# A change to a kernel

A Trainium2 kernel in raw Bass. Each change is traced through the code before it is run; then its result is given, and at the end why.

## The inputs

The reference program's inputs, by name, type and shape:

~~~text
L0_attn_x_bld: float32 [8, 512, 256]
L0_attn_Wq: float32 [256, 16, 64]
L0_attn_Wkv_down: float32 [256, 64]
L0_attn_Wk_up: float32 [64, 16, 64]
L0_attn_Wv_up: float32 [64, 16, 64]
L0_attn_Wout: float32 [16, 64, 256]
L0_ffn_gate_w: float32 [256, 16]
L0_ffn_gate_b: float32 [16]
L0_ffn_shared_wg: float32 [256, 128]
L0_ffn_shared_wu: float32 [256, 128]
L0_ffn_shared_wd: float32 [128, 256]
L0_ffn_experts_wg: float32 [16, 256, 128]
L0_ffn_experts_wu: float32 [16, 256, 128]
L0_ffn_experts_wd: float32 [16, 128, 256]
L1_attn_W_DQ: float32 [128, 16]
L1_attn_W_UQ: float32 [16, 128]
L1_attn_W_DKV: float32 [256, 16]
L1_attn_W_UKV: float32 [32, 256]
L1_attn_W_QR: float32 [64, 16]
L1_attn_W_KR: float32 [64, 16]
L1_attn_W_O: float32 [16, 16]
L1_attn_q_norm_w: float32 [16]
L1_attn_k_norm_w: float32 [16]
L1_ffn_W_fc: float32 [1024, 256]
L1_ffn_W_proj: float32 [256, 1024]
~~~

## The kernel

This version passes the check below. Parts that the changes do not touch are left out, as marked.

~~~python
from contextlib import ExitStack
import numpy as np
import concourse.bass as bass
from concourse import mybir
from concourse.alu_op_type import AluOpType as ALU
F32 = mybir.dt.float32
R32 = mybir.dt.float32r
U32 = mybir.dt.uint32
I32 = mybir.dt.int32
ACT = mybir.ActivationFunctionType
AX = mybir.AxisListType
P = 128
B, L, D = 8, 512, 256
KT = D // P
TT = L // P
NT = B * TT
H = 16
LD = 64
NPAIR = H // 2
E, I = 16, 128
NW = E + 1
HD = D // H
FF = 1024
NF = FF // P
LN_EPS = 1e-5
RMS_EPS = 1.1920929e-07
MASKED = -1.0e30
QOFF = [P * i * (i + 1) // 2 for i in range(TT + 1)]
TRI = QOFF[TT]
# ... lines 30 to 35 left out
class Held:
    def __init__(self, nc, ctx, stage):
        self.nc, self.ctx, self.stage, self.sems = nc, ctx, stage, []
        ctx.callback(self.clear)
    def clear(self):
        self.nc.clear_and_free_semaphores(self.sems)
        self.nc.all_engine_barrier()
    def sb(self, name, shape, dt=F32):
        return self.ctx.enter_context(self.nc.sbuf_tensor(f"{self.stage}_{name}", shape, dt))
    def ps(self, name):
        return self.ctx.enter_context(self.nc.psum_tensor(f"{self.stage}_{name}", [P, 512], F32))
    def sem(self, name, from1=False):
        self.sems.append(self.nc.alloc_semaphore(f"{self.stage}_{name}" + ("_from1" if from1 else "")))
        return self.sems[-1]
# ... lines 50 to 56 left out
        self.C, self.ring, self.normed = C, ring, normed
        self.back = 3 if normed else 2
        self.prob, self.probT = C.probs[:, 0:4, :], C.probs[:, 4:4 + ring, :]
        self.negmax = S.sb("negmax", [P, 4, TT])
        self.rowsum, self.recip = (S.sb(n, [P, ring, TT]) for n in ("rowsum", "recip"))
        self.ps_score = [S.ps(f"ps_score{g}") for g in range(3)]
        self.ps_trans = [S.ps(f"ps_trans{g}") for g in range(2)]
        self.s_score, self.s_max, self.s_exp, self.s_recip, self.s_norm, self.s_trans, self.passed = (
            S.sem(n) for n in ("score", "max", "exp", "recip", "norm", "trans", "passed"))
        self.s_pt_act, self.s_pt_dve = S.sem("pt_act", True), S.sem("pt_dve", True)
    def scores(self, pe, n, h, product):
        for g, tiles in enumerate(SGROUP):
# ... lines 69 to 76 left out
        for g, tiles in enumerate(SGROUP):
# ... lines 78 to 153 left out
def over_batches(slot, eng, lag, ahead=1):
# ... lines 155 to 171 left out
def layer0_attention(nc, X, folded, C, A, s_const, meanwhile):
    with ExitStack() as ctx:
        S = Held(nc, ctx, "a0")
# ... lines 175 to 180 left out
        with ExitStack() as pctx:
            W = Held(nc, pctx, "a0w")
# ... lines 183 to 275 left out
                def _(pool):
                    pool.memset(C.minus_half[:], -0.5)
# ... lines 278 to 286 left out
        ps_q, ps_y, ps_kv = S.ps("ps_q"), S.ps("ps_y"), S.ps("ps_kv")
        s_xtok, s_qdma = S.sem("xtok"), [
            [S.sem(f"qdma{p}{c}") for c in range(2)] for p in range(2)]
        s_lat, s_v, s_q, s_y, s_out = S.sem("lat"), S.sem("v"), S.sem("q"), S.sem("y"), S.sem("out", True)
# ... lines 291 to 474 left out
            def _(pool):
                for b in range(B):
                    meanwhile(pool, b)
                    ln.root(pool, b)
class LayerNorm:
    def __init__(self, S, C, X, n):
        self.C, self.X, self.n = C, X, n
        self.res = S.sb("res", [P, n, D])
        self.stats, self.mv, self.rstd = S.sb("stats", [P, n, 6]), S.sb("mv", [P, n, 2]), S.sb("rstd", [P, n])
        self.s_sum, self.s_x = S.sem("ln_sum", True), S.sem("ln_x", True)
        self.s_stat, self.s_mv, self.s_var, self.s_rstd, self.passed = (
            S.sem("ln_" + k) for k in ("stat", "mv", "var", "rstd", "pass"))
        self.passed_pool = S.sem("ln_pass_pool")
# ... lines 488 to 498 left out
    def root(self, pool, b, at=0, n=None):
        n = n or self.n
        pool.wait_ge(self.s_mv, b * n + n)
        pool.sem_inc(self.passed_pool, 1)
        rstd = self.rstd[:, at:at + n]
        pool.tensor_scalar(rstd, self.mv[:, at:at + n, 1], LN_EPS, None, ALU.add).then_inc(self.s_var, 1)
        pool.wait_ge(self.s_var, b + 1)
        pool.sem_inc(self.passed_pool, 1)
        pool.tensor_tensor(rstd, rstd, self.C.minus_half[:, 0:n], ALU.pow).then_inc(self.s_rstd, 1)
    def write(self, dve, b):
        dve.wait_ge(self.s_rstd, b + 1)
        for t in range(self.n):
            dve.tensor_scalar(self.X[:, bass.ds(b * self.n + t, 1), :].rearrange("p o d -> p (o d)"),
                              self.res[:, t, :], self.mv[:, t, 0:1], self.rstd[:, t:t + 1],
                              ALU.subtract, ALU.mult).then_inc(self.s_x, 1)
NS = 80
SLOTS = NS * P
GT = 4
GL = GT * P
NG = NT // GT
# ... lines 519 to 525 left out
    def __init__(self, S, C, X):
        self.C, self.X = C, X
        self.tok = [S.sb(f"tok{j}", [P, GT, D]) for j in range(2)]
        self.xs = [S.sb(f"xs{j}", [P, KT, GL]) for j in range(2)]
        self.ps = [S.ps(f"ps_turn{k}") for k in range(KT)]
        self.s_tok, self.s_turn, self.s_xs = S.sem("tok"), S.sem("turn"), S.sem("xs")
        self.passed = S.sem("tok_pass")
# ... lines 533 to 538 left out
    def turn(self, pe, g, j):
        pe.wait_ge(self.s_tok, g + 1)
        for k in range(KT):
            if due(g * KT - KT + k + 1):
                pe.wait_ge(self.s_xs, g * KT - KT + k + 1)
            for t in range(GT):
                last = pe.transpose(self.ps[k][:, P * t:P * (t + 1)],
                                    self.tok[j][:, t, P * k:P * (k + 1)], self.C.ident[:])
            last.then_inc(self.s_turn, 1)
    def keep(self, act, g, j):
        for k in range(KT):
            act.wait_ge(self.s_turn, g * KT + k + 1)
            act.activation(self.xs[j][:, k, :], self.ps[k][:], ACT.Copy).then_inc(self.s_xs, 1)
# ... lines 552 to 559 left out
        S = Held(nc, ctx, "es")
# ... lines 561 to 565 left out
        self.before = S.sb("before", [P, P])
        self.thr = S.sb("thr", [P, 32])
        self.lower = S.sb("lower", [P, E, E])
        self.cols, self.token = S.sb("cols", [P, P]), S.sb("token", [P, NT])
        self.s_w, self.s_small = S.sem("w"), S.sem("small")
        self.rows = nc.dram_tensor("token_rows", (NT * P, D), F32).ap()
        self.Y = nc.dram_tensor("slot_out", (SLOTS, D), F32).ap()
# ... lines 573 to 593 left out
def route_and_share(nc, X, base, slot, weight, tile_expert, source, z, s_z, C, ES):
    with ExitStack() as ctx:
        S = Held(nc, ctx, "mr")
        bias, iota, tiota, before, thr, lower = (
            ES.bias, ES.iota, ES.tiota, ES.before, ES.thr, ES.lower)
        wgu, wd = ES.shared_gu, ES.shared_d
        ones = S.sb("ones", [P, P])
        xs = C.probs[:].rearrange("p r t -> p (r t)")[:, 0:KT * NT * P].rearrange("p (k t) -> p k t", k=KT)
# ... lines 602 to 606 left out
        count = S.sb("count", [P, NT, E])
        ahead, pair_sum = S.sb("ahead", [P, NT + 1, E]), S.sb("pair_sum", [P, 2, E])
        pos = S.sb("pos", [P, NT, E])
        prod = S.sb("prod", [P, E, E])
        tiles, first, after = S.sb("tiles", [P, E]), S.sb("first", [P, E]), S.sb("after", [P, E])
# ... lines 612 to 621 left out
        hid = [S.sb(f"hid{j}", [I, GL]) for j in range(2)]
        sig = [gact[j][0:E, :] for j in range(2)]
        ps_turn = [S.ps(f"ps_turn{k}") for k in range(KT)]
# ... lines 625 to 627 left out
        s_turn, s_xs, s_gate, s_sig, s_back = (S.sem(n) for n in ("turn", "xs", "gate", "sig", "back"))
        s_ones, s_v, s_count, s_rank, s_slot = (S.sem(n) for n in ("ones", "v", "count", "rank", "slot"))
        s_gu, s_silu, s_lin, s_hid, s_hid_late, s_down, s_kept = (
            S.sem(n) for n in ("gu", "silu", "lin", "hid", "hid_late", "down", "kept"))
        s_rows, s_within, s_row_hot, s_hit, s_tile_hot, s_inv, s_source = (
            S.sem(n) for n in ("rows", "within", "row_hot", "hit", "tile_hot", "inv", "source"))
# ... lines 634 to 655 left out
        with nc.Block() as blk:
            @blk.sync
            def _(sp):
                rows = ES.rows.rearrange("(t p) d -> p t d", p=P)
                for g in range(NG):
                    sp.dma_start(rows[:, tiles_of(g), :], X[:, tiles_of(g), :]).then_inc(s_rows, 16)
                sp.wait_ge(s_rows, 16 * NG)
            @blk.gpsimd
            def _(pool):
                for g in range(SHARED):
                    product(pool, g)
                pool.wait_ge(s_source, 1)
                pool.wait_ge(s_rows, 16 * NG)
                for n in range(NFIRST):
                    pool.indirect_dma_start(z[n][:], None, ES.rows,
                                            bass.IndirectOffsetOnAxis(source[:, n:n + 1], 0)
                                            ).then_inc(s_z[n], 16)
            @blk.tensor
            def _(pe):
                pe.wait_ge(ES.s_small, ES.small)
                def turn(g):
                    for k in range(KT):
                        if g >= 1:
                            pe.wait_ge(s_xs, KT * (g - 1) + k + 1)
                        for t in range(GT):
                            last = pe.transpose(ps_turn[k][:, P * t:P * (t + 1)],
                                                X[:, g * GT + t, P * k:P * (k + 1)], C.ident[:])
                        last.then_inc(s_turn, 1)
# ... lines 684 to 699 left out
                def up(g, parts=(0, 1)):
# ... lines 701 to 711 left out
                def down(g):
                    need_hid(pe, g)
                    for c in range(2):
                        if g >= 1:
                            pe.wait_ge(s_kept, 2 * (g - 1) + c + 1)
                        for t in range(2):
                            last = pe.matmul(ps_d[c][:, D * t:D * (t + 1)],
                                             hid[g % 2][:, P * (2 * c + t):P * (2 * c + t + 1)], wd[:],
                                             start=True, stop=True)
                        last.then_inc(s_down, 1)
# ... lines 722 to 757 left out
            def _(act):
                def keep(g):
                    for k in range(KT):
                        act.wait_ge(s_turn, KT * g + k + 1)
                        act.activation(xs[:, k, g * GL:(g + 1) * GL], ps_turn[k][:], ACT.Copy).then_inc(s_xs, 1)
# ... lines 763 to 806 left out
            def _(dve):
# ... lines 808 to 895 left out
def experts(nc, X, base, tile_expert, source, z, s_z, C, ES):
    Y, wgu, wd = ES.Y, ES.wgu, ES.wd
    with ExitStack() as ctx:
        S = Held(nc, ctx, "m3")
# ... lines 900 to 903 left out
        hid = [S.sb(f"hid{r}", [P, I]) for r in range(2)]
        hidT = [S.sb(f"hidT{r}", [I, P]) for r in range(2)]
        ps_zT, ps_gu, ps_hT, ps_y = ([S.ps(f"{n}{r}") for r in range(2)]
                                     for n in ("ps_zT", "ps_gu", "ps_hT", "ps_y"))
        s_out = [S.sem(f"out{r}") for r in range(R)]
        s_zT, s_zTc, s_gu, s_silu, s_hid, s_hT, s_hTc, s_y, s_yc, s_pass = (
            S.sem(n) for n in ("zT", "zTc", "gu", "silu", "hid", "hT", "hTc", "y", "yc", "pass"))
        def walk(eng, slot, first=0, last=NS + 3):
# ... lines 912 to 920 left out
        with nc.Block() as blk:
            @blk.sync
            def _(sp):
                def slot(n, q, r):
# ... lines 925 to 934 left out
            def _(pool):
                for n in range(NFIRST, NS):
                    if n >= R:
                        pool.wait_ge(s_zT, n - R + 1)
                    pool.indirect_dma_start(z[n % R][:], None, ES.rows,
                                            bass.IndirectOffsetOnAxis(source[:, n:n + 1], 0)
                                            ).then_inc(s_z[n % R], 16)
            @blk.tensor
            def _(pe):
                def expert_of(m):
                    return pe.value_load(tile_expert[0:1, bass.ds(m, 1)], min_val=0, max_val=E - 1)
                def slot(n, q, r):
# ... lines 947 to 986 left out
            def _(act):
                def slot(n, q, r):
# ... lines 989 to 1003 left out
            def _(dve):
                def slot(n, q, r):
# ... lines 1006 to 1033 left out
def layer0_experts(nc, X, slot, weight, ES, C):
    with ExitStack() as ctx:
        S = Held(nc, ctx, "m")
# ... lines 1037 to 1039 left out
        z, s_z = [S.sb(f"z{r}", [P, D]) for r in range(NZ)], [S.sem(f"z{r}") for r in range(NZ)]
        route_and_share(nc, X, base, slot, weight, tile_expert, source, z, s_z, C, ES)
        experts(nc, X, base, tile_expert, source, z, s_z, C, ES)
HH = 8
SQ, SK, SV, SG = range(4)
HV = 32
QUAD = 4
NQ = 4
NGATHER = TT
NV = 4
NHEADS = B * H
NQUADS = NHEADS // QUAD
NFRONT = B * KT
KCOL = [0, L, L + 3 * P, L + 5 * P]
KLEN = [L, 3 * P, 2 * P, P]
# ... lines 1055 to 1061 stand in the diff
        w, qk_norm, mean8 = folded
        xs = [S.sb(f"xs{k}", [P, L]) for k in range(KT)]
        raw_q, raw_k = S.sb("raw_q", [P, L]), [S.sb(f"raw_k{k}", [P, L]) for k in range(2)]
        sq = S.sb("sq", [P, 2, L])
        ms = S.sb("ms", [P, 2, TT, HH])
        roots = S.sb("roots", [P, 2, TT, P])
        fin = [sq[:, 1, :], sq[:, 0, :]]
# ... lines 1069 to 1075 stand in the diff
        probT = C.probs
        xs_late = probT[:].rearrange("p r t -> p (r t)")[:, 0:KT * NT * P].rearrange("p (k t) -> p k t", k=KT)
        gact, lin, hid = junk[:, 0:GL], junk[:, GL:2 * GL], S.sb("hid", [P, GL])
        yq = S.sb("yq", [P, L])
# ... lines 1080 to 1086 stand in the diff
        ps_st = [S.ps(f"ps_st{g}") for g in range(2)]
        ps_a, ps_b, ps_y = S.ps("ps_a"), S.ps("ps_b"), S.ps("ps_y")
        s_fill, s_clear, s_one = S.sem("fill"), S.sem("clear"), S.sem("one")
        s_turn, s_xs, s_raw, s_rawc, s_sq = (S.sem(n) for n in ("turn", "xs", "raw", "rawc", "sq"))
        s_ms, s_msc, s_root, s_wide, s_g = (S.sem(n) for n in ("ms", "msc", "root", "wide", "g"))
        s_bc, s_fin, s_kn, s_hi, s_lo = (S.sem(n) for n in ("bc", "fin", "kn", "hi", "lo"))
        s_v, s_vc = S.sem("v"), S.sem("vc")
# ... lines 1094 to 1096 left out
        s_score, s_max, s_st, s_stc = (S.sem(n) for n in ("score", "max", "st", "stc"))
        s_shift, s_cut = S.sem("shift"), S.sem("cut")
        s_y, s_yc, s_yt, s_recip, s_part, s_sum = (S.sem(n) for n in ("y", "yc", "yt", "recip", "part", "sum"))
        s_got = [S.sem(f"got{j}") for j in range(NGATHER)]
        s_mix, s_cstat, s_cmv, s_cvar, s_crstd, s_cx = (
            S.sem(n) for n in ("mix", "cstat", "cmv", "cvar", "crstd", "cx"))
        s_cbias, s_bias = S.sem("cbias"), S.sem("bias")
        s_gu, s_silu, s_lin, s_hid, s_down, s_share = (
            S.sem(n) for n in ("gu", "silu", "lin", "hid", "down", "share"))
        s_stat, s_mv, s_var, s_rstd, s_x = (S.sem(n) for n in ("stat", "mv", "var", "rstd", "x"))
# ... lines 1107 to 1109 left out
        STATS, LAST_ROOT, WRITE = (32, 34, 40, 42), 43, (46, 48, 50, 52)
# ... lines 1111 to 1119 left out
        def turned(n):
            return (n - 5) // QUAD if 5 <= n < NHEADS + 5 and n % QUAD == 1 else None
        def st_item(n, r):
            return 3 * (n - BACK) + r + min(NQUADS, (n - 1) // QUAD)
        def turn_item(u):
            return 3 * max(0, QUAD * u + 5 - BACK) + u
        def used(u):
            return st_item(QUAD * u + QUAD - 1 + BACK, 2) + 1
# ... lines 1128 to 1133 stand in the diff
                sp.wait_ge(s_clear, 2 * NQ)
                def spread(f, a):
                    k = f % 2
                    if f >= 2:
                        for u in (2 * f - 4, 2 * f - 3):
                            sp.wait_ge(s_rd[u % NQ], 9 * 16 * (u // NQ + 1))
                    for m, when in ((2 * a, s_hi), (2 * a + 1, s_lo)):
# ... lines 1141 to 1143 left out
                def fill(u):
# ... lines 1145 to 1153 left out
                    half = slice(QUAD * (u % 2), QUAD * (u % 2 + 1))
                    for c in range(4):
                        rows = slice(HD * c, HD * (c + 1))
# ... lines 1157 to 1160 left out
                def shifts(u):
                    sp.wait_ge(s_stc, turn_item(u) + 1)
                    sp.dma_start(QS[u % NQ][ONE:ONE + 1, :, :].rearrange("o j t -> o (j t)").bitcast(F32),
                                 shift[u % 2][:].bitcast(F32)).then_inc(s_shift, 16)
                for n in SLOTS_ALL:
# ... lines 1166 to 1168 left out
                        spread(front_at(n, 10), 0)
                    if front_at(n, 15) is not None:
                        spread(front_at(n, 15), 1)
                    if front_at(n, 19) is not None:
# ... lines 1173 to 1178 stand in the diff
                    pool.memset(V[j][:, :, :, HD:HV], 1.0).then_inc(s_one, 1)
                def root(f, a, half):
                    pool.wait_ge(s_msc, f * 2 + a + 1)
                    at = ms[:, a, 2 * half:2 * half + 2, :].rearrange("p t h -> p (t h)")
                    pool.tensor_tensor(at, at, C.minus_half[:, 0:2 * HH], ALU.pow).then_inc(s_root, 1)
# ... lines 1184 to 1190 left out
                def gather(b, t):
                    n = b * TT + t
                    if n >= NGATHER:
                        pool.wait_ge(s_mix, 2 * (n - NGATHER + 1))
                    for c in range(2):
# ... lines 1196 to 1198 left out
                        ).then_inc(s_got[n % NGATHER], 16)
                def combined_root(b):
                    pool.wait_ge(s_cmv, TT * (b + 1))
                    at = crstd[:, b % 2, :]
                    pool.tensor_scalar(at, cmv[:, b % 2, :, 1], LN_EPS, None, ALU.add).then_inc(s_cvar, 1)
# ... lines 1204 to 1221 left out
                def cut(m):
# ... lines 1223 to 1225 left out
                    for at, when in ((upper, 1), (lower, 2)):
                        pool.wait_ge(s_stc, st_item(m + BACK, when) + 1)
                        pool.affine_select(out=at, in_=at, pattern=[[0, 2], [1, P]], compare_op=ALU.is_ge,
                                           fill=0.0, base=0, channel_multiplier=-1).then_inc(s_cut, 1)
                for n in SLOTS_ALL:
# ... lines 1231 to 1239 left out
                    if front_at(n, 7) is not None:
                        root(front_at(n, 7), 1, 1)
                        widen(front_at(n, 7), 1)
                    for b, t in tiles_at(n, GATHER):
                        gather(b, t)
                    if batch_at(n, ROOT) is not None:
# ... lines 1246 to 1251 stand in the diff
                    pe.wait_ge(s_cx, TT * (f // KT + 1))
                    if f >= 1:
                        pe.wait_ge(s_msc, 2 * f)
                    for t in range(TT):
                        last = pe.transpose(ps_a[:, P * t:P * (t + 1)],
                                            X[:, f // KT * TT + t, P * (f % KT):P * (f % KT + 1)], C.ident[:])
                    last.then_inc(s_turn, 1)
                def project(f, to):
                    if to == SQ:
                        pe.wait_ge(s_xs, f + 1)
# ... lines 1262 to 1265 left out
                    else:
                        pe.wait_ge(s_rawc, min(2 * f + 4, 2 * NFRONT))
# ... lines 1268 to 1357 left out
                def up(i):
                    if i >= 2:
                        pe.wait_ge(s_silu, i - 1)
                        pe.wait_ge(s_lin, i - 1)
                    at = slice((SHARED + i) * GL, (SHARED + i + 1) * GL)
                    for c in range(2):
                        for k in range(KT):
                            last = pe.matmul(ps_gu[i % 2][c][:], C.shared_gu[:, k, c, :], xs_late[:, k, at],
                                             start=k == 0, stop=k == KT - 1)
                        last.then_inc(s_gu, 1)
                def down(i):
                    pe.wait_ge(s_hid, i + 1)
                    for c in range(2):
                        if i >= 1:
                            pe.wait_ge(s_share, 2 * (i - 1) + c + 1)
                        for t in range(2):
                            last = pe.matmul(ps_st[c][:, D * t:D * (t + 1)],
                                             hid[:, P * (2 * c + t):P * (2 * c + t + 1)], C.shared_d[:],
                                             start=True, stop=True)
                        last.then_inc(s_down, 1)
# ... lines 1378 to 1381 left out
                for n in SLOTS_ALL:
                    if n == 0:
                        pe.wait_ge(s_share, 2 * NLATE)
                    if 0 <= n < NHEADS:
                        scores(n)
                    if turned(n) is not None:
# ... lines 1388 to 1393 stand in the diff
                        attend((n - 13) // QUAD, (1, 2, 3))
                    if front_at(n, 9) is not None:
                        values(front_at(n, 9))
                    if front_at(n, 1) is not None:
# ... lines 1398 to 1414 left out
                    if n == LATE:
                        up(2)
                    if n == LATE + 2:
                        up(3)
                        down(2)
                    if n == LATE + 6:
# ... lines 1421 to 1426 stand in the diff
                def parts(i):
                    if i >= 1:
                        act.wait_ge(s_hid, i)
                    act.wait_ge(s_gu, 2 * i + 1)
                    act.activation(gact, ps_gu[i % 2][0][:], ACT.Silu).then_inc(s_silu, 1)
                    act.wait_ge(s_gu, 2 * i + 2)
                    act.activation(lin, ps_gu[i % 2][1][:], ACT.Copy).then_inc(s_lin, 1)
                for buf in QS:
                    act.activation(buf[ONE:P, :, :], filler, ACT.Copy, scale=0.0).then_inc(s_clear, 1)
                parts(0)
                for buf in KS[0:2]:
                    act.activation(buf[ONE:P, :, :], filler, ACT.Copy, scale=0.0, bias=1.0).then_inc(s_clear, 1)
                parts(1)
                for buf in KS[2:NQ]:
                    act.activation(buf[ONE:P, :, :], filler, ACT.Copy, scale=0.0, bias=1.0).then_inc(s_clear, 1)
                def features(f):
                    act.wait_ge(s_turn, f + 1)
# ... lines 1444 to 1446 left out
                    act.activation(xs[f % 2][:], ps_a[:], ACT.Copy).then_inc(s_xs, 1)
                def keep(f, a):
                    act.wait_ge(s_raw, f * 2 + a + 1)
                    if a and f >= 2:
                        act.wait_ge(s_fin, 2 * f - 2)
                    if not a and f >= 1:
                        act.wait_ge(s_fin, 2 * f - 1)
                    act.activation(raw(f, a)[:], ps_b[:], ACT.Copy).then_inc(s_rawc, 1)
# ... lines 1455 to 1470 left out
                def high(f, a):
# ... lines 1472 to 1499 left out
                def write(b, t):
                    act.wait_ge(s_bias, 2 * b + 2)
                    at = X[:, b * TT + t, :]
                    act.activation(at, at, ACT.Identity, scale=rstd[:, b % 2, t:t + 1],
                                   bias=bias[:, b % 2, t:t + 1]).then_inc(s_x, 1)
                for n in SLOTS_ALL:
# ... lines 1506 to 1509 left out
                    if n >= 12 and n % QUAD == 2 and (n - 14) // QUAD < NQUADS:
                        u = (n - 14) // QUAD
                        act.wait_ge(s_y, u + 1)
                        if u >= 1:
                            act.wait_ge(s_yt, u)
                            act.wait_ge(s_sum, u)
                        act.activation(yq[:], ps_y[:], ACT.Copy).then_inc(s_yc, 1)
# ... lines 1517 to 1522 left out
                    if front_at(n, 1) is not None:
                        keep(front_at(n, 1), 0)
                    if front_at(n, 2) is not None:
                        square(front_at(n, 2), 0)
                        keep(front_at(n, 2), 1)
                    if front_at(n, 3) is not None:
# ... lines 1529 to 1534 stand in the diff
                        parts(3)
                    for b, t in tiles_at(n, NORM):
                        combined(b, t)
                    for b, t in tiles_at(n, WRITE):
# ... lines 1539 to 1544 stand in the diff
                    dve.memset(buf[:], 0.0)
                def low(f, a):
                    dve.wait_ge(s_hi, f * 2 + a + 1)
                    if f >= 1:
                        dve.wait_ge((s_wk if a else s_wq)[(f - 1) % 2], 32 * ((f - 1) // 2 + 1))
                    dve.tensor_tensor(words[2 * a + 1][:], fin[a], words[2 * a][:].bitcast(F32),
                                       ALU.subtract).then_inc(s_lo, 1)
                def product(i):
# ... lines 1553 to 1556 left out
                    dve.tensor_tensor(hid[:], gact, lin, ALU.mult).then_inc(s_hid, 1)
                def add(i):
                    for c in range(2):
# ... lines 1560 to 1562 left out
                        dve.scalar_tensor_tensor(at, at, 2.0, ps_st[c][:].rearrange("p (t d) -> p t d", d=D),
                                                 ALU.mult, ALU.add).then_inc(s_share, 1)
                def mix(b, t):
                    n = b * TT + t
                    dve.wait_ge(s_got[n % NGATHER], 32 * (n // NGATHER + 1))
# ... lines 1568 to 1615 left out
                def outputs(u):
                    b, cols = u // QUAD, slice(QUAD * HD * (u % QUAD), QUAD * HD * (u % QUAD + 1))
# ... lines 1618 to 1635 left out
                for n in SLOTS_ALL:
# ... lines 1637 to 1664 left out
                    if n == LATE + 5:
                        add(2)
                    if n == LATE + 7:
                        add(3)
                    if n >= 12 and n % QUAD == 3 and (n - 15) // QUAD < NQUADS:
# ... lines 1670 to 1840 stand in the diff
        X = C.sb("X", [P, NT, D])
        C.ident, C.mask = C.sb("ident", [P, P]), C.sb("mask", [P, L])
        C.probs = C.sb("probs", [P, 2 * QUAD, TRI])
        C.shared_gu, C.shared_d = C.sb("shared_gu", [P, KT, 2, I]), C.sb("shared_d", [I, D])
        C.minus_half = C.sb("minus_half", [P, 2 * TT * HH])
        s_const = C.sem("const")
        slot, weight = C.sb("slot", [P, NT, 2], U32), C.sb("weight", [P, NT, 2])
        folded = C.sb("w", [P, 4, P]), C.sb("qk_norm", [P, 2]), C.sb("mean8", [P, HH])
        with ExitStack() as ectx:
            ES = ExpertStore(nc, ectx, C)
# ... lines 1851 to 1858 stand in the diff
    mask = np.zeros((P, L), f32)
    mask[:, L - P:] = np.where(after, f32(MASKED), f32(0))
    heads = np.kron(np.eye(HH), np.ones((HD, HD))).astype(f32)
    rows = lambda a: np.ascontiguousarray(np.broadcast_to(np.asarray(a, f32), (P,) + np.shape(a)))
    return {
        "ident": np.eye(P, dtype=f32), "mask": mask, "before": after.astype(f32),
# ... lines 1865 to 1869 left out
def laid_out(i):
    a0, f0, a1, f1 = "L0_attn_", "L0_ffn_", "L1_attn_", "L1_ffn_"
    eight = lambda a: np.tile(a, (1, HH))
    out = {
# ... lines 1874 to 1884 left out
        "qk_norm": np.stack([np.tile(i[a1 + "q_norm_w"], HH), np.tile(i[a1 + "k_norm_w"], HH)], 1),
# ... lines 1886 to 1888 left out
def kernel(**inputs):
# ... lines 1890 to 1893 left out
    A = {k: nc.dram_tensor(f"in_{k}", v.shape, mybir.dt.from_np(v.dtype), kind="ExternalInput").ap()
         for k, v in arrays.items()}
    A["out"] = nc.dram_tensor("out", (B, L, D), F32, kind="ExternalOutput").ap()
# ... lines 1897 to 1899 left out
~~~

## The check

Each version is built for the chip and then run in the instruction-level simulator with its race detector on. The run must end, and the outputs must be finite and agree with the reference within bounds. A version can fail by a data race, a semaphore race, a deadlock, NaN or inf, wrong values, a read of memory that it has not written, or a refusal by the build. The simulator fills memory that was never written with NaN and refuses most reads of bytes that still belong to an earlier tile. The race detector takes semaphore waits and drains, with what follows from them, as order. Queue order serves between TensorE's matmuls and transposes, except in the row-tile case below; on another engine it does not order a compute instruction's write after an earlier compute instruction's read, whatever the distance. It also counts as data races, when nothing orders them, two engines on one PSUM bank and 32-partition quadrant, reads included; two matmuls from different row tiles of one tiling mode into one bank and quadrant; and two Pool instructions in which different Q7 cores both read or both write the same 16 partitions, the cores being counted from each operand's start partition. A wait on an engine's compute instruction covers its earlier compute instructions. Most reads of SBUF or PSUM bytes last written under another tensor's name are refused, padding included.

## Change 1, to the kernel above

~~~diff
--- before.py
+++ after.py
@@ -1055,7 +1055,137 @@
 BACK = 7
 LEAD = 23
 ONE = 4 * HD
-def layer1_attention(nc, X, folded, slot, weight, Y, C, A):
+NC = 2 * NG
+STEPS, BETA, THRESHOLD = 5, 0.9, 1.0
+def spike_thresholds(steps, beta, threshold):
+    f32 = np.float32
+    def spikes(y):
+        mem, count = f32(0), 0
+        for _ in range(steps):
+            reset = f32(mem - f32(threshold) > 0)
+            mem = (f32(beta) * mem + y) - reset * f32(threshold)
+            count += int(mem - f32(threshold) > 0)
+        return count
+    out = []
+    for n in range(1, steps + 1):
+        low, high = 0, int(f32(8.0).view(np.uint32))
+        while high - low > 1:
+            mid = (low + high) // 2
+            low, high = (low, mid) if spikes(np.uint32(mid).view(f32)) >= n else (mid, high)
+        out.append(float(np.uint32(high).view(f32)))
+    return out
+def chunk_tiles(m):
+    return (2 * m, 2 * m + 1) if m < NC - 1 else (NC - 1 + m,)
+def tiles_until(m):
+    return chunk_tiles(m)[-1] + 1
+class FeedForward:
+    def __init__(self, S, X, C, A, wfc, wpj, xs, hid, pos, acc, ps_turn, ps_h, ps_y):
+        self.X, self.C, self.A = X, C, A
+        self.wfc, self.wpj, self.xs, self.hid, self.pos, self.acc = wfc, wpj, xs, hid, pos, acc
+        self.ps_turn, self.ps_h, self.ps_y = ps_turn, ps_h, ps_y
+        self.theta = spike_thresholds(STEPS, BETA, THRESHOLD)
+        self.stats, self.mv, self.rstd = S.sb("f_stats", [P, 2, 2, 6]), S.sb("f_mv", [P, 2, 2, 2]), S.sb("f_rstd", [P, 2, 2])
+        self.s_wfc0, self.s_wfc, self.s_wpj, self.s_turn, self.s_xs, self.s_h, self.s_pos, self.s_hid, self.s_y = (
+            S.sem(n) for n in ("f_wfc0", "f_wfc", "f_wpj", "f_turn", "f_xs", "f_h", "f_pos", "f_hid", "f_y"))
+        self.s_count, self.s_sum, self.s_stat, self.s_mv, self.s_var, self.s_rstd, self.s_x, self.s_store = (
+            S.sem(n) for n in ("f_count", "f_sum", "f_stat", "f_mv", "f_var", "f_rstd", "f_x", "f_store"))
+    def load(self, sp):
+        wfcT = self.A["wfcT"].rearrange("(k p) f -> p k f", p=P)
+        for cols, sem in ((slice(0, 2 * P), self.s_wfc0), (slice(2 * P, FF), self.s_wfc)):
+            sp.dma_start(self.wfc[:, :, cols], wfcT[:, :, cols]).then_inc(sem, 16)
+        sp.dma_start(self.wpj, self.A["wpjT"].rearrange("(k p) d -> p k d", p=P)).then_inc(self.s_wpj, 16)
+    def store(self, sp, m):
+        out = self.A["out"].rearrange("b (t p) d -> p (b t) d", p=P)
+        rows = slice(chunk_tiles(m)[0], tiles_until(m))
+        sp.wait_ge(self.s_x, tiles_until(m))
+        sp.dma_start(out[:, rows, :], self.X[:, rows, :]).then_inc(self.s_store, 16)
+    def root(self, pool, m):
+        at = self.rstd[:, m % 2, 0:len(chunk_tiles(m))]
+        pool.wait_ge(self.s_mv, tiles_until(m))
+        if m >= 2:
+            pool.wait_ge(self.s_x, tiles_until(m - 2))
+        pool.tensor_scalar(at, self.mv[:, m % 2, 0:len(chunk_tiles(m)), 1], LN_EPS, None, ALU.add
+                           ).then_inc(self.s_var, 1)
+        pool.wait_ge(self.s_var, m + 1)
+        pool.tensor_tensor(at, at, self.C.minus_half[:, 0:len(chunk_tiles(m))], ALU.pow).then_inc(self.s_rstd, 1)
+    def turn(self, pe, g):
+        for k in range(KT):
+            if g >= 1:
+                pe.wait_ge(self.s_xs, g * KT - KT + k + 1)
+            for t in range(GT):
+                last = pe.transpose(self.ps_turn[k][:, P * t:P * (t + 1)],
+                                    self.X[:, g * GT + t, P * k:P * (k + 1)], self.C.ident[:])
+            last.then_inc(self.s_turn, 1)
+    def up(self, pe, g, f):
+        if f == 0:
+            pe.wait_ge(self.s_xs, g * KT + KT)
+        if g == 0 and f in (0, 2):
+            pe.wait_ge(self.s_wfc if f else self.s_wfc0, 16)
+        if g * NF + f >= 2:
+            pe.wait_ge(self.s_pos, g * NF + f - 1)
+        for k in range(KT):
+            last = pe.matmul(self.ps_h[f % 2][:], self.wfc[:, k, P * f:P * (f + 1)], self.xs[g % 2][k],
+                             start=k == 0, stop=k == KT - 1)
+        last.then_inc(self.s_h, 1)
+    def down(self, pe, g):
+        if g == 0:
+            pe.wait_ge(self.s_wpj, 16)
+        pe.wait_ge(self.s_hid, g * NF + NF)
+        for t in range(GT):
+            if t % 2 == 0 and g >= 1:
+                pe.wait_ge(self.s_count, STEPS * (g * 2 + t // 2 - 1))
+            for f in range(NF):
+                last = pe.matmul(self.ps_y[t // 2][:, D * (t % 2):D * (t % 2 + 1)],
+                                 self.hid[g % 2][f][:, P * t:P * (t + 1)], self.wpj[:, f, :],
+                                 start=f == 0, stop=f == NF - 1)
+            last.then_inc(self.s_y, 1)
+    def keep(self, act, g):
+        for k in range(KT):
+            act.wait_ge(self.s_turn, g * KT + k + 1)
+            if g >= 2:
+                act.wait_ge(self.s_h, (g - 2) * NF + NF)
+            act.activation(self.xs[g % 2][k], self.ps_turn[k][:], ACT.Copy).then_inc(self.s_xs, 1)
+    def hide(self, act, g, f):
+        n = g * NF + f
+        if g >= 2 and f == 0:
+            act.wait_ge(self.s_y, GT * (g - 1))
+        act.wait_ge(self.s_h, n + 1)
+        if n >= 2:
+            act.wait_ge(self.s_hid, n - 1)
+        act.activation(self.pos[f % 2][:], self.ps_h[f % 2][:], ACT.Relu).then_inc(self.s_pos, 1)
+        act.wait_ge(self.s_pos, n + 1)
+        act.activation(self.hid[g % 2][f], self.pos[f % 2][:], ACT.Square).then_inc(self.s_hid, 1)
+    def count(self, dve, m):
+        c, tiles = m % 2, chunk_tiles(m)
+        cols = slice(D * (tiles[0] % 2), D * (tiles[-1] % 2 + 1))
+        y, acc = self.ps_y[tiles[0] // 2 % 2][:, cols], self.acc[c][:, cols]
+        dve.wait_ge(self.s_y, tiles_until(m))
+        if m >= 2:
+            dve.wait_ge(self.s_sum, m - 1)
+        dve.tensor_scalar(acc, y, self.theta[0], None, ALU.is_ge).then_inc(self.s_count, 1)
+        for i in range(1, STEPS):
+            dve.wait_ge(self.s_count, STEPS * m + i)
+            dve.scalar_tensor_tensor(acc, y, self.theta[i], acc, ALU.is_ge, ALU.add).then_inc(self.s_count, 1)
+        dve.wait_ge(self.s_count, STEPS * m + STEPS)
+        dve.wait_ge(self.s_turn, (tiles[0] // GT) * KT + KT)
+        at = self.X[:, tiles[0]:tiles[-1] + 1, :].rearrange("p t d -> p (t d)")
+        dve.scalar_tensor_tensor(at, acc, 1.0 / STEPS, at, ALU.mult, ALU.add).then_inc(self.s_sum, 1)
+        dve.wait_ge(self.s_sum, m + 1)
+        for k, t in enumerate(tiles):
+            dve.bn_stats(self.stats[:, c, k, :], self.X[:, t, :]).then_inc(self.s_stat, 1)
+        if m >= 2:
+            dve.wait_ge(self.s_x, tiles_until(m - 2))
+        for k, t in enumerate(tiles):
+            dve.wait_ge(self.s_stat, t + 1)
+            dve.bn_aggr(self.mv[:, c, k, :], self.stats[:, c, k, :]).then_inc(self.s_mv, 1)
+    def write(self, dve, m):
+        c = m % 2
+        dve.wait_ge(self.s_rstd, m + 1)
+        for k, t in enumerate(chunk_tiles(m)):
+            at = self.X[:, t, :]
+            dve.tensor_scalar(at, at, self.mv[:, c, k, 0:1], self.rstd[:, c, k:k + 1], ALU.subtract,
+                              ALU.mult).then_inc(self.s_x, 1)
+def layer1(nc, X, folded, slot, weight, Y, C, A):
     bounce = nc.dram_tensor("bounce", (2, 4, P, L), F32).ap()
     with ExitStack() as ctx:
         S = Held(nc, ctx, "a1")
@@ -1069,7 +1199,8 @@
         words = [S.sb(f"words{m}", [P, L], R32) for m in range(4)]
         QS = [S.sb(f"qs{j}", [P, QUAD, L], R32) for j in range(NQ)]
         KS = [S.sb(f"ks{j}", [P, QUAD, L], R32) for j in range(NQ)]
-        V = [S.sb(f"v{j}", [P, TT, HH, HV]) for j in range(NV)]
+        v_all = S.sb("v", [P, NV, TT, HH, HV])
+        V = [v_all[:, j] for j in range(NV)]
         junk = S.sb("junk", [P, TRI - P])
         negmax = [S.sb(f"negmax{j}", [P, P]) for j in range(2)]
         shift = [S.sb(f"shift{j}", [QUAD * TT, P], R32) for j in range(2)]
@@ -1080,7 +1211,8 @@
         recip = S.sb("recip", [P, TT, QUAD])
         part = yq[:, 0:TT * QUAD * HD].rearrange("p (t j d) -> p t j d", t=TT, j=QUAD)
         stats, mv, rstd = S.sb("stats", [P, TT, 6]), S.sb("mv", [P, 2, TT, 2]), S.sb("rstd", [P, 2, TT])
-        got = [S.sb(f"got{j}", [P, 2, D]) for j in range(NGATHER)]
+        got_all = S.sb("got", [P, NGATHER, 2, D])
+        got = [got_all[:, j] for j in range(NGATHER)]
         cstats, cmv, crstd = S.sb("cstats", [P, TT, 6]), S.sb("cmv", [P, 2, TT, 2]), S.sb("crstd", [P, 2, TT])
         cbias, bias = S.sb("cbias", [P, 2, TT]), S.sb("bias", [P, 2, TT])
         ps_score = [S.ps(f"ps_score{g}") for g in range(3)]
@@ -1128,6 +1260,18 @@
         NLATE = NG - SHARED
         LATE = 3 - LEAD
         ps_gu = [(ps_score[0], ps_score[1]), (ps_score[2], ps_y)]
+        half = [probT[:].rearrange("p r t -> p (r t)")[:, QUAD * TRI * j:QUAD * TRI * (j + 1)] for j in range(2)]
+        wide = lambda j, i: half[j][:, GL * i:GL * (i + 1)]
+        acc = roots[:].rearrange("p a t d -> p a (t d)")
+        FFN = FeedForward(
+            S, X, C, A, wfc=v_all[:, 0:2].rearrange("p k t h d -> p k (t h d)"),
+            wpj=got_all[:].rearrange("p n c d -> p (n c) d"),
+            xs=[[sq[:, k, :] for k in range(KT)], [raw_k[k][:] for k in range(KT)]],
+            hid=[[junk[:, 0:GL], junk[:, GL:2 * GL], raw_q[:], hid[:]] + [wide(0, i) for i in range(NF - QUAD)],
+                 [wide(1, i) for i in range(NF)]],
+            pos=xs, acc=[acc[:, c, :] for c in range(2)],
+            ps_turn=[ps_a, ps_b], ps_h=ps_score[0:2], ps_y=[ps_score[2], ps_st[0]])
+        TURN0, TURN1, UP0, UP1, LOAD = NHEADS, NHEADS + 2, NHEADS + 2, NHEADS + 12, NHEADS - 4
         with nc.Block() as blk:
             @blk.sync
             def _(sp):
@@ -1173,6 +1317,13 @@
                         fill(2 * front_at(n, 19))
                     if front_at(n, 23) is not None:
                         fill(2 * front_at(n, 23) + 1)
+                    if n == LOAD:
+                        sp.wait_ge(s_y, 2 * (NFRONT - 2))
+                        sp.wait_ge(s_mix, 2 * NT)
+                        FFN.load(sp)
+                for m in range(NC + 1):
+                    FFN.store(sp, m)
+                sp.wait_ge(FFN.s_store, 16 * (NC + 1))
             @blk.gpsimd
             def _(pool):
                 for j in range(NV):
@@ -1246,6 +1397,8 @@
                         combined_root(batch_at(n, ROOT))
                     if batch_at(n, LAST_ROOT) is not None:
                         last_root(batch_at(n, LAST_ROOT))
+                for m in range(NC + 1):
+                    FFN.root(pool, m)
             @blk.tensor
             def _(pe):
                 def turn(f):
@@ -1388,6 +1541,18 @@
                         turn_max(turned(n))
                     if BACK <= n < NHEADS + BACK:
                         exponents(n - BACK, (0, 1))
+                    if n == TURN0:
+                        pe.wait_ge(s_lo, 2 * NFRONT)
+                        pe.wait_ge(s_vc, NFRONT)
+                        pe.wait_ge(s_x, TT)
+                        FFN.turn(pe, 0)
+                    if n == TURN1:
+                        pe.wait_ge(s_x, 2 * TT)
+                        FFN.turn(pe, 1)
+                    if n == UP0:
+                        pe.wait_ge(s_max, TT * NHEADS)
+                    if UP0 <= n < UP0 + NF:
+                        FFN.up(pe, 0, n - UP0)
                     if n >= 12 and n % QUAD == 0 and (n - 12) // QUAD < NQUADS:
                         attend((n - 12) // QUAD, (0,))
                     if n >= 12 and n % QUAD == 1 and (n - 13) // QUAD < NQUADS:
@@ -1421,6 +1586,19 @@
                         down(3)
                     if BACK <= n < NHEADS + BACK:
                         exponents(n - BACK, (2,))
+                for f in range(NF):
+                    FFN.up(pe, 1, f)
+                for g in range(2, NG + 1):
+                    if g < NG:
+                        pe.wait_ge(s_x, TT * (g + 1))
+                        FFN.turn(pe, g)
+                    if g == 2:
+                        pe.wait_ge(s_stc, st_item(NHEADS - 1 + BACK, 2) + 1)
+                    FFN.down(pe, g - 2)
+                    if g < NG:
+                        for f in range(NF):
+                            FFN.up(pe, g, f)
+                FFN.down(pe, NG - 1)
             @blk.scalar
             def _(act):
                 filler = C.mask[ONE:P, :].unsqueeze(1).to_broadcast([P - ONE, QUAD, L])
@@ -1529,6 +1707,23 @@
                         square(front_at(n, 3), 1)
                     if front_at(n, -2) is not None:
                         features(front_at(n, -2))
+                    if n == TURN0 + 1:
+                        act.wait_ge(s_lo, 2 * NFRONT)
+                        FFN.keep(act, 0)
+                    if n == UP0:
+                        act.wait_ge(s_max, TT * NHEADS)
+                        act.wait_ge(s_share, 2 * NLATE)
+                    if n == UP0 + QUAD:
+                        act.wait_ge(s_y, NQUADS - 1)
+                    if UP0 <= n < UP0 + NF:
+                        FFN.hide(act, 0, n - UP0)
+                    if n == TURN1 + 1:
+                        FFN.keep(act, 1)
+                    if n == UP1:
+                        act.wait_ge(s_y, NQUADS)
+                        for f in range(NF):
+                            FFN.hide(act, 1, f)
+                        FFN.keep(act, 2)
                     if n == LATE:
                         parts(2)
                     if n == LATE + 2:
@@ -1539,6 +1734,11 @@
                         write(b, t)
                     if BACK <= n < NHEADS + BACK:
                         exps(n - BACK, (2,))
+                for g in range(2, NG):
+                    for f in range(NF):
+                        FFN.hide(act, g, f)
+                    if g + 1 < NG:
+                        FFN.keep(act, g + 1)
             @blk.vector
             def _(dve):
                 for buf in negmax:
@@ -1670,171 +1870,11 @@
                         outputs((n - 15) // QUAD)
                     for b, t in tiles_at(n, STATS):
                         statistics(b, t)
-                dve.wait_ge(s_x, B * TT)
-NC = 2 * NG
-def spike_thresholds(steps, beta, threshold):
-    f32 = np.float32
-    def spikes(y):
-        mem, count = f32(0), 0
-        for _ in range(steps):
-            reset = f32(mem - f32(threshold) > 0)
-            mem = (f32(beta) * mem + y) - reset * f32(threshold)
-            count += int(mem - f32(threshold) > 0)
-        return count
-    out = []
-    for n in range(1, steps + 1):
-        low, high = 0, int(f32(8.0).view(np.uint32))
-        while high - low > 1:
-            mid = (low + high) // 2
-            low, high = (low, mid) if spikes(np.uint32(mid).view(f32)) >= n else (mid, high)
-        out.append(float(np.uint32(high).view(f32)))
-    return out
-def layer1_ffn(nc, X, C, A):
-    STEPS, BETA, THRESHOLD = 5, 0.9, 1.0
-    theta = spike_thresholds(STEPS, BETA, THRESHOLD)
-    with ExitStack() as ctx:
-        S = Held(nc, ctx, "f1")
-        wfc = S.sb("wfc", [P, KT, FF])
-        wpj = S.sb("wpj", [P, NF, D])
-        xs = [S.sb(f"xs{j}", [P, KT, GL]) for j in range(2)]
-        hid = [S.sb(f"hid{j}", [P, NF, GL]) for j in range(2)]
-        pos = [S.sb(f"pos{j}", [P, GL]) for j in range(2)]
-        acc = [S.sb(f"acc{j}", [P, GL]) for j in range(2)]
-        stats, mv, rstd = S.sb("stats", [P, 2, 2, 6]), S.sb("mv", [P, 2, 2, 2]), S.sb("rstd", [P, 2, 2])
-        ps_turn = [S.ps(f"ps_turn{k}") for k in range(KT)]
-        ps_h = [S.ps(f"ps_h{j}") for j in range(2)]
-        ps_y = [S.ps(f"ps_y{c}") for c in range(2)]
-        s_wfc0, s_wfc, s_wpj, s_turn, s_xs, s_h, s_pos, s_hid, s_y = (
-            S.sem(n) for n in ("wfc0", "wfc", "wpj", "turn", "xs", "h", "pos", "hid", "y"))
-        s_count, s_sum, s_stat, s_mv, s_var, s_rstd, s_x, s_store = (
-            S.sem(n) for n in ("count", "sum", "stat", "mv", "var", "rstd", "x", "store"))
-        with nc.Block() as blk:
-            @blk.sync
-            def _(sp):
-                wfcT = A["wfcT"].rearrange("(k p) f -> p k f", p=P)
-                for cols, sem in ((slice(0, 2 * P), s_wfc0), (slice(2 * P, FF), s_wfc)):
-                    sp.dma_start(wfc[:, :, cols], wfcT[:, :, cols]).then_inc(sem, 16)
-                sp.dma_start(wpj[:], A["wpjT"].rearrange("(k p) d -> p k d", p=P)).then_inc(s_wpj, 16)
-                out = A["out"].rearrange("b (t p) d -> p (b t) d", p=P)
-                for n in range(NC):
-                    sp.wait_ge(s_x, 2 * n + 2)
-                    sp.dma_start(out[:, 2 * n:2 * n + 2, :], X[:, 2 * n:2 * n + 2, :]).then_inc(s_store, 16)
-                sp.wait_ge(s_store, 16 * NC)
-            @blk.gpsimd
-            def _(pool):
-                for n in range(NC):
-                    c = n % 2
-                    pool.wait_ge(s_mv, 2 * n + 2)
-                    if n >= 2:
-                        pool.wait_ge(s_x, 2 * n - 2)
-                    pool.tensor_scalar(rstd[:, c, :], mv[:, c, :, 1], LN_EPS, None, ALU.add).then_inc(s_var, 1)
-                    pool.wait_ge(s_var, n + 1)
-                    pool.tensor_tensor(rstd[:, c, :], rstd[:, c, :], C.minus_half[:, 0:2], ALU.pow
-                                       ).then_inc(s_rstd, 1)
-            @blk.tensor
-            def _(pe):
-                def turn(g):
-                    for k in range(KT):
-                        if g >= 1:
-                            pe.wait_ge(s_xs, g * KT - KT + k + 1)
-                        for t in range(GT):
-                            last = pe.transpose(ps_turn[k][:, P * t:P * (t + 1)],
-                                                X[:, g * GT + t, P * k:P * (k + 1)], C.ident[:])
-                        last.then_inc(s_turn, 1)
-                def up(g):
-                    pe.wait_ge(s_xs, g * KT + KT)
-                    for f in range(NF):
-                        if g == 0 and f in (0, 2):
-                            pe.wait_ge(s_wfc if f else s_wfc0, 16)
-                        if g * NF + f >= 2:
-                            pe.wait_ge(s_pos, g * NF + f - 1)
-                        for k in range(KT):
-                            last = pe.matmul(ps_h[f % 2][:], wfc[:, k, P * f:P * (f + 1)], xs[g % 2][:, k, :],
-                                             start=k == 0, stop=k == KT - 1)
-                        last.then_inc(s_h, 1)
-                def down(g):
-                    if g == 0:
-                        pe.wait_ge(s_wpj, 16)
-                    pe.wait_ge(s_hid, g * NF + NF)
-                    for t in range(GT):
-                        if t % 2 == 0 and g >= 1:
-                            pe.wait_ge(s_count, STEPS * (g * 2 + t // 2 - 1))
-                        for f in range(NF):
-                            last = pe.matmul(ps_y[t // 2][:, D * (t % 2):D * (t % 2 + 1)],
-                                             hid[g % 2][:, f, P * t:P * (t + 1)], wpj[:, f, :],
-                                             start=f == 0, stop=f == NF - 1)
-                        if t % 2:
-                            last.then_inc(s_y, 1)
-                turn(0)
-                turn(1)
-                up(0)
-                for g in range(1, NG):
-                    up(g)
-                    if g + 1 < NG:
-                        turn(g + 1)
-                    down(g - 1)
-                down(NG - 1)
-            @blk.scalar
-            def _(act):
-                def keep(g):
-                    for k in range(KT):
-                        act.wait_ge(s_turn, g * KT + k + 1)
-                        if g >= 2:
-                            act.wait_ge(s_h, (g - 2) * NF + NF)
-                        act.activation(xs[g % 2][:, k, :], ps_turn[k][:], ACT.Copy).then_inc(s_xs, 1)
-                keep(0)
-                for g in range(NG):
-                    if g == 0:
-                        keep(1)
-                    if g >= 2:
-                        act.wait_ge(s_y, g * 2 - 2)
-                    for f in range(NF):
-                        n = g * NF + f
-                        act.wait_ge(s_h, n + 1)
-                        if n >= 2:
-                            act.wait_ge(s_hid, n - 1)
-                        act.activation(pos[f % 2][:], ps_h[f % 2][:], ACT.Relu).then_inc(s_pos, 1)
-                        act.wait_ge(s_pos, n + 1)
-                        act.activation(hid[g % 2][:, f, :], pos[f % 2][:], ACT.Square).then_inc(s_hid, 1)
-                    if 1 <= g < NG - 1:
-                        keep(g + 1)
-            @blk.vector
-            def _(dve):
-                def count(n):
-                    c = n % 2
-                    dve.wait_ge(s_y, n + 1)
-                    if n >= 2:
-                        dve.wait_ge(s_sum, n - 1)
-                    dve.tensor_scalar(acc[c][:], ps_y[c][:], theta[0], None, ALU.is_ge).then_inc(s_count, 1)
-                    for i in range(1, STEPS):
-                        dve.wait_ge(s_count, STEPS * n + i)
-                        dve.scalar_tensor_tensor(acc[c][:], ps_y[c][:], theta[i], acc[c][:], ALU.is_ge,
-                                                 ALU.add).then_inc(s_count, 1)
-                    dve.wait_ge(s_count, STEPS * n + STEPS)
-                    dve.wait_ge(s_turn, (n // 2) * KT + KT)
-                    at = X[:, 2 * n:2 * n + 2, :].rearrange("p t d -> p (t d)")
-                    dve.scalar_tensor_tensor(at, acc[c][:], 1.0 / STEPS, at, ALU.mult, ALU.add
-                                             ).then_inc(s_sum, 1)
-                    dve.wait_ge(s_sum, n + 1)
-                    for t in range(2):
-                        dve.bn_stats(stats[:, c, t, :], X[:, 2 * n + t, :]).then_inc(s_stat, 1)
-                    if n >= 2:
-                        dve.wait_ge(s_x, 2 * n - 2)
-                    for t in range(2):
-                        dve.wait_ge(s_stat, 2 * n + t + 1)
-                        dve.bn_aggr(mv[:, c, t, :], stats[:, c, t, :]).then_inc(s_mv, 1)
-                def write(n):
-                    c = n % 2
-                    dve.wait_ge(s_rstd, n + 1)
-                    for t in range(2):
-                        at = X[:, 2 * n + t, :]
-                        dve.tensor_scalar(at, at, mv[:, c, t, 0:1], rstd[:, c, t:t + 1], ALU.subtract,
-                                          ALU.mult).then_inc(s_x, 1)
-                for n in range(NC):
-                    count(n)
-                    if n >= 1:
-                        write(n - 1)
-                write(NC - 1)
+                for m in range(NC + 1):
+                    FFN.count(dve, m)
+                    if m >= 1:
+                        FFN.write(dve, m - 1)
+                FFN.write(dve, NC)
 def build(nc, A):
     with ExitStack() as ctx:
         C = Held(nc, ctx, "c")
@@ -1851,8 +1891,7 @@
             layer0_attention(nc, X, folded, C, A, s_const, lambda pool, b: ES.part(pool, A, b))
             layer0_experts(nc, X, slot, weight, ES, C)
             Y = ES.Y
-        layer1_attention(nc, X, folded, slot, weight, Y, C, A)
-        layer1_ffn(nc, X, C, A)
+        layer1(nc, X, folded, slot, weight, Y, C, A)
 def shape_constants():
     f32 = np.float32
     after = np.arange(P)[None, :] > np.arange(P)[:, None]
~~~

### Trace

**Step 1, the hunks in order.**
- `FeedForward`, `chunk_tiles` and `tiles_until` replace `layer1_ffn`; 17 semaphores `f_*` and three small tiles are new.
- `v_all` and `got_all` merge the `V` and `got` tiles.
- `FFN` is built on borrowed memory: `wfc` on V[0:2], `wpj` on got, xs on `sq`/`raw_k`, hid on `junk`/`raw_q`/`hid`/probs, pos on `xs`, acc on `roots`; banks are ps_a, ps_b, ps_score[0..2] and ps_st[0].
- SP: loads at slot 124, then 17 stores. Pool: 17 roots.
- PE: turns at slots 128 and 130, `up(0,f)` at 130..137, then the group loop.
- ACT: `keep`/`hide` inside and after the slots.
- DVE: final wait removed, 17 counts and writes added.
- `build`: one call instead of two.

**Step 2, chunk arithmetic.** NT = 32, NG = 8, NC = 16. `chunk_tiles(0)` = (0,1), `chunk_tiles(7)` = (14,15), `chunk_tiles(14)` = (28,29), `chunk_tiles(15)` = (30,), `chunk_tiles(16)` = (31,). `tiles_until` gives 2, 16, 30, 31, 32. All 32 tiles are covered once, and 17 stores match `16 * (NC + 1)`.

**Step 3, do the weight loads overwrite live data?** `wfc` is V[0] and V[1], each 4·8·32 = 1024 = FF columns, so the shape holds. SP waits `s_y >= 28`, which is quads 0..27; with two quads per front that is fronts 0..13. If V is taken modulo four, fronts 14 and 15 live in V[2] and V[3]; the indexing itself is in left-out lines. `wpj` needs 8·256 columns and got has 4·2·256. `s_mix >= 64` is two per tile for 32 tiles, the full total implied by `2 * (n - NGATHER + 1)`. Attend 27 is issued at slot 121, before 124, so nothing stalls.

**Step 4, are the borrowed hid and xs buffers free?** A half of probs is 4·1280 = 5120 floats; `wide(1,7)` ends at 4096. Half 0 is written from f = 4 at slot 134 after `s_y >= 31`, so quad 30 is consumed; half 1 after `s_y >= 32`. `junk` and the score banks are guarded by `s_max >= 512`, `hid` by `s_share`, and `sq` by `s_lo >= 32`, since `low` reads `fin`, which is `sq`. `pos` on `xs` is written after `s_h`, a PE increment that covers PE's earlier reads. These waits stand ahead of the writes.

**Step 5, first use of the banks.** `ps_score[0:2]` is written by `up` after `s_max >= 512`. `ps_st[0]` is first written by `down(0)` after `s_stc >= st_item(134,2)+1` = 3·127+2+32+1 = 416, equal to 384 exponent items plus 32 turn items. ps_a and ps_b are written at slot 128 after `s_lo` and `s_vc`. Where the `yq` transposes land is left out, so no claim is made there.

**Step 6, can the queues lock?** ACT at slot 140 runs `hide(1,f)` and `keep(2)`, which need PE's `up(1,f)` and `turn(2)`, issued after PE's slots. `turn(2)` wants `s_x >= 12` (batches 0..2, early) and `s_xs >= 3`, supplied by `keep(1)`. No printed PE slot needs ACT work beyond slot 140. Then PE runs `down(0)`, `up(2)`; ACT's `hide(2,0)` wants `s_y >= 4`, which `down(0)` gives. `turn(3)` wants `s_xs >= 5`, from `keep(2)`; `keep(3)` follows `hide(2)`. The last, `turn(7)`, wants `s_x >= 32`, and ACT's slot writes come before its own group loop. No cycle shows.

**Step 7, Pool and DVE ring of two.** `count(m)` issues `bn_aggr` after `s_x >= tiles_until(m-2)`, and `write(m-2)` was issued in the previous iteration. `root(15)` waits `s_mv >= 31` and `s_x >= 28`, using a one-column slice of rstd[1]. `bn_stats` for tile 30 raises `s_stat` to 31, matching `t + 1`. These counts agree. DVE's X write is ordered after PE's transpose by `s_turn`, and PE had waited on the layer's `s_x`.

**Step 8, does `count` read a bank that PE is still writing?** The increment changed: `down` now has `last.then_inc(self.s_y, 1)` for each t, with no `if t % 2`. For m = 0, `s_y >= 2` means tiles 0 and 1 are complete, both halves of ps_y[0]. PE goes on to ps_y[1] and comes back to ps_y[0] only in `down(1)`, whose t = 0 waits `s_count >= 5`. That closes m = 0. In the middle, `down(3)` t = 2 waits `s_count >= 5·(6+1-1)` = 30, so counts 0..5 are finished; count(5) read ps_y[1]. That closes too.

**Step 9, the last trip.** In `down(7)`, t = 2 waits `s_count >= 5·(14+1-1)` = 70, so count(13) is out of ps_y[1]. Tile 30 goes to `ps_y[1][:, 0:256]` and raises `s_y` to 31. Then t = 3: the guard `if t % 2 == 0 and g >= 1` is false, so eight matmuls go without a wait to `ps_y[1][:, 256:512]`, the other half of the same bank.

On DVE, count(15) has tiles (30,), cols 0:256, and y = `ps_y[30 // 2 % 2]` = ps_y[1]. It waits `s_y >= 31`, which is met before tile 31 is computed. Its `tensor_scalar` and four `scalar_tensor_tensor` read ps_st[0] in all four quadrants while PE writes that bank in all four.

Does anything order them? PE waits on no semaphore between t = 2 and t = 3. DVE's other waits in count(15), `s_sum >= 14`, `s_count` and `s_turn >= 16` among them, say nothing of tile 31; `s_y >= 32` comes only in count(16). So the pair is unordered. The columns are disjoint, but the Trainium skill's PSUM page says to guard by bank and quadrant, not by address, and that a TensorE write against a VectorE read collides even at disjoint columns.

**Step 10, the rest.** Count(16) waits `s_y >= 32`, after which PE writes no more. Accumulation flags are sound: tile 30's group is closed before tile 31's start clears the bank's bits. New DVE operands take one PSUM input each, which the PSUM page allows; `hide` and `keep` read PSUM from ACT, also allowed.

**Step 11, weighing.** The single fault met is the split of the final chunk into one-tile counts, while `ps_y[1]` still pairs tiles 30 and 31 in one bank. It needs no particular schedule, because no wait separates the two accesses. The deadlock, space and uninitialised-read suspicions found no support in the printed lines. The forecast is a data race on ps_st[0] between PE's tile 31 matmuls and DVE's count(15) reads.

Verdict before the run: it fails with a data race (chance of passing: 5 in 100).

### Result

The version failed with a data race.

~~~text
PsumBankConflict: PSUM bank conflict (core 0): DVE READ(a1_ps_st0) and the earlier PE WRITE(a1_ps_st0) both use PSUM bank 3, partitions 0-31, and nothing orders them: the earlier instruction is PE instruction #6634 and engine DVE is only synchronized with PE instructions through #6626.
Prior Instruction I-12622 :  PE Matmult out=[dt.float32@a1_ps_st0_set+256:[[512, 128], [1, 256]]] in=[dt.float32@a1_got_set+1792:[[2048, 128], [1, 256]], dt.float32@c_probs_set+9088:[[10240, 128], [1, 128]]] start_tensor_calc=False stop_tensor_calc=True tile_size=(128, 128) tile_position=(0, 0)  update:S[a1_f_y]++1
Current Instruction I-17446 : DVE TensorScalarPtr wait:S[a1_f_sum]>=14 out=[dt.float32@a1_roots_set+512:[[1024, 128], [1, 256]]] in=[dt.float32@a1_ps_st0_set:[[512, 128], [1, 256]], 0.24419431388378143] op0=AluOpType.is_ge reverse0=False op1=AluOpType.bypass reverse1=False apply_transpose=False is_tensor_scalar_addr=False is_scalar_tensor_tensor=False is_tensor_tensor_scan=False negate_second_output=False  update:S[a1_f_count]++1
~~~

## Trying a fix

Step 9 found it: PE #6634 is tile 31's last matmul, update `a1_f_y`, at columns from 256; the DVE read at `a1_ps_st0` is count(15), ordered only through #6626, tile 30's last. Tile 31 needs another bank: `ps_turn[0]`, already released by `up(7)`'s `s_xs` wait.

~~~diff
--- before.py
+++ after.py
@@ -1128,4 +1128,6 @@
                              start=k == 0, stop=k == KT - 1)
         last.then_inc(self.s_h, 1)
+    def bank(self, t):
+        return self.ps_turn[0] if t == NT - 1 else self.ps_y[t // 2 % 2]
     def down(self, pe, g):
         if g == 0:
@@ -1136,5 +1138,5 @@
                 pe.wait_ge(self.s_count, STEPS * (g * 2 + t // 2 - 1))
             for f in range(NF):
-                last = pe.matmul(self.ps_y[t // 2][:, D * (t % 2):D * (t % 2 + 1)],
+                last = pe.matmul(self.bank(g * GT + t)[:, D * (t % 2):D * (t % 2 + 1)],
                                  self.hid[g % 2][f][:, P * t:P * (t + 1)], self.wpj[:, f, :],
                                  start=f == 0, stop=f == NF - 1)
@@ -1159,5 +1161,5 @@
         c, tiles = m % 2, chunk_tiles(m)
         cols = slice(D * (tiles[0] % 2), D * (tiles[-1] % 2 + 1))
-        y, acc = self.ps_y[tiles[0] // 2 % 2][:, cols], self.acc[c][:, cols]
+        y, acc = self.bank(tiles[0])[:, cols], self.acc[c][:, cols]
         dve.wait_ge(self.s_y, tiles_until(m))
         if m >= 2:
~~~

Count(15) and tile 31 now use different banks, so the final split still overlaps. `up(7,0)` waits `s_xs >= 16`, after ACT's last reads of both turn banks, and no later `turn` follows. Count(16) reads ps_a after `s_y >= 32`. No allocation or semaphore is added. The remaining risk is a hidden fault in the two one-tile tails, though their counts and slices agree. Chance of passing: 93 in 100.

The patched version passed the check.

The run confirms that separate banks for tiles 30 and 31 remove the conflict and that the check finds no second fault behind it; the patched version was not run on a chip. The patch cures the fault: it adds no wait, keeps the one-tile chunks and lets `count(15)` overlap tile 31's matmuls. It gives up nothing of the change. No other chunk splits a bank between a reader and a writer.

## Why change 1 failed

The deciding rule is in the Trainium skill's PSUM page and in the check: two engines may not use one bank and quadrant unordered, even at disjoint columns. Before the change, `down` raised `s_y` only under `if t % 2`, and each count waited for both tiles of its pair, so no count began while its bank was still being filled.

On the chip the fault shows if the two overlap in time: the page reports an error and mostly wrong data for the reader. No run on a chip is shown here.

The trace in hindsight. The forecast was right, by the real cause, and step 9 decided it. Step 5 left out where the `yq` transposes land, step 3 the index into `V`, and step 6 saw only the printed slots; the patched version, whose edits do not touch those lines, supports that they hold in the simulator. The failing run alone would not settle them.

To carry over. When a chunk sharing one PSUM bank is split so that a reader starts after its first half, check whether the producer still writes the other half of that bank, in the same 32-partition quadrants, with nothing to order the two; disjoint columns do not separate the engines.
